# A change to a kernel

A Trainium2 kernel in Tile. Each change is traced through the code before it is run; then its result is given, and at the end why.

## The inputs

The reference program's inputs, by name, type and shape:

~~~text
x: float32 [32, 56, 56, 96]
L0_conv_w_qkv: float32 [96, 288]
L0_conv_b_qkv: float32 [288]
L0_conv_pos_embedding: float32 [13, 13]
L0_conv_w_out: float32 [96, 96]
L0_conv_b_out: float32 [96]
L0_ffn_W1: float32 [384, 96]
L0_ffn_b1: float32 [384]
L0_ffn_W2: float32 [96, 384]
L0_ffn_b2: float32 [96]
L1_conv_ln_gamma: float32 [96]
L1_conv_ln_beta: float32 [96]
L1_conv_W_expand: float32 [96, 192]
L1_conv_W_gate: float32 [96, 192]
L1_conv_A: float32 [192, 16]
L1_conv_B: float32 [192, 16]
L1_conv_C: float32 [192, 16]
L1_conv_D: float32 [192]
L1_conv_W_out: float32 [192, 96]
L1_ffn_W1: float32 [384, 96]
L1_ffn_b1: float32 [384]
L1_ffn_W2: float32 [96, 384]
L1_ffn_b2: float32 [96]
~~~

## The kernel

This version passes the check below.

~~~python
from contextlib import ExitStack
import concourse.bass as bass
import concourse.tile as tile
from concourse import mybir
from concourse.masks import make_identity
from concourse._compat import with_exitstack
F32 = mybir.dt.float32
F16 = mybir.dt.float16
F8 = mybir.dt.float8e5
I32 = mybir.dt.int32
AF = mybir.ActivationFunctionType
ALU = mybir.AluOpType
AX = mybir.AxisListType
C = 96
HW = 56
WS = 7
SH = 3
NH = 3
HD = 32
HID = 4 * C
E = 2 * C
EH = E // 2
RS = 64
UNIT = 16
NS = 16
TP = 2 * HW
G = 7
NBLK = 4
NRP = NBLK * G
NTOK = G * TP
NPAIR = 8
W2 = WS * WS
OVER = 64 - W2
HALF = NPAIR * W2
MASKED = -1.0e30
LNC_EPS = 1e-6
LNT_EPS = 1e-5
SSM_EPS = 1e-3
QSCALE = float(C) ** -0.5
SAFE = 30.0
PIPELINED = (
    "uc3:4 uc0:4 SC2:7 GA2:7 cf1:3 eg:9 SC3:7 gt1:8 eo:2 cf0:3 eg1:8 na:1 kg:10 yf:3 GA3:7 pr:2 LD:0 "
    "zf:3 ta:1 hg0:9 bf:3 ad:2 hg1:9 sf:2 ea:1 kf:3 SC1:7 GA1:7 pf:2 hg2:9 xg0:9 SC4:7 xg1:9 v:1 se:3 "
    "GA4:7 rg0:9 xg2:9 pe:3 SC0:7 q:1 ev:1 nf:2 k:1 ek:1 GA0:7 rg1:9 eq:1 tf:2 cg0:9 so:8 cg1:9 ef:2 "
    "ne:3 hf1:2 te:3 rg2:9 cg2:9 as:8 sg:8 xf1:2 yg:9 sc:1 rf1:2 xe:3 hf2:2 zg:9 r0:3 SC5:7 st2:1 "
    "ex2:1 st1:1 xf2:2 GA5:7 bg:9 ex1:1 st0:1 pu1:3 th1:3 hf0:2 xf0:2 ex0:1 uc1:3 gt0:7 pu2:3 rf2:2 "
    "pg:8 ng:8 av:1 cf2:2 pu0:3 rf0:2 eg0:7 th2:3 uc2:3 pu3:3 ST:10 sa:0 pa:0 th0:3 tg:8 rc:1 th3:3 "
    "tro:1 "
)
IN_TURN = (
    "LD:0 sa:0 pa:0 na:0 ta:0 ea:0 q:0 eq:0 k:0 ek:0 v:0 ev:0 any:0 av_any:0 rc:0 tro:0 eo:0 pr:0 ad:0 "
    "sf:0 pf:0 nf:0 tf:0 ef:0 hf0:0 xf0:0 rf0:0 cf0:0 hf1:0 xf1:0 rf1:0 cf1:0 hf2:0 xf2:0 rf2:0 cf2:0 "
    "yf:0 zf:0 bf:0 kf:0 se:0 pe:0 ne:0 te:0 xe:0 r0:0 pu0:0 th0:0 uc0:0 pu1:0 th1:0 uc1:0 pu2:0 th2:0 "
    "uc2:0 pu3:0 th3:0 uc3:0 SC0:3 GA0:3 SC1:3 GA1:3 SC2:3 GA2:3 SC3:3 GA3:3 SC4:3 GA4:3 SC5:3 GA5:3 "
    "gt0:3 eg0:3 gt1:3 eg1:3 so:3 as:3 sg:3 pg:3 ng:3 tg:3 eg:3 hg0:3 xg0:3 rg0:3 cg0:3 hg1:3 xg1:3 "
    "rg1:3 cg1:3 hg2:3 xg2:3 rg2:3 cg2:3 yg:3 zg:3 bg:3 kg:3 ST:3"
)
@with_exitstack
def kernel_body(
    ctx: ExitStack,
    tc: tile.TileContext,
    x: bass.AP,
    w_qkv: bass.AP,
    b_qkv: bass.AP,
    pos: bass.AP,
    w_out: bass.AP,
    b_out: bass.AP,
    f0_w1: bass.AP,
    f0_b1: bass.AP,
    f0_w2: bass.AP,
    f0_b2: bass.AP,
    gamma: bass.AP,
    beta: bass.AP,
    w_expand: bass.AP,
    w_gate: bass.AP,
    ssm_a: bass.AP,
    ssm_b: bass.AP,
    ssm_c: bass.AP,
    ssm_d: bass.AP,
    ssm_w_out: bass.AP,
    f1_w1: bass.AP,
    f1_b1: bass.AP,
    f1_w2: bass.AP,
    f1_b2: bass.AP,
    out: bass.AP,
):
    nc = tc.nc
    nimg = x.shape[0]
    nblocks = nimg * NBLK
    const = ctx.enter_context(tc.tile_pool(name="const", bufs=1))
    xpool = ctx.enter_context(tc.tile_pool(name="xpool", bufs=11))
    one = ctx.enter_context(tc.tile_pool(name="one", bufs=1))
    two = ctx.enter_context(tc.tile_pool(name="two", bufs=2))
    three = ctx.enter_context(tc.tile_pool(name="three", bufs=3))
    six = ctx.enter_context(tc.tile_pool(name="six", bufs=6))
    psum = ctx.enter_context(tc.tile_pool(name="psum", bufs=4, space=bass.MemoryType.PSUM))
    dram = ctx.enter_context(tc.tile_pool(name="dram", bufs=1, space=bass.MemoryType.DRAM))
    def banks(name):
        return psum.tile([128, 2, 512], F32, tag="ps", name=name)
    def block_dmas(i, t, xb):
        img, blk = i // NBLK, i % NBLK
        for wr in range(2):
            h0 = 2 * WS * blk + wr * WS + SH
            for a0, a1, r0 in ((0, min(WS, HW - h0), h0), (min(WS, HW - h0), WS, 0)):
                if a0 < a1:
                    rows = t[img, r0 : r0 + a1 - a0].rearrange("a w c -> w a c")
                    p0 = wr * HW
                    yield xb[p0 : p0 + HW - SH, a0:a1, :], rows[SH:HW]
                    yield xb[p0 + HW - SH : p0 + HW, a0:a1, :], rows[0:SH]
    xtiles = {}
    ident = const.tile([128, 128], F32, name="ident")
    make_identity(nc, ident)
    ident8 = const.tile([TP, TP], F8, name="ident8")
    nc.vector.tensor_copy(ident8, ident[0:TP, 0:TP], saturate=False)
    neg_half = const.tile([TP, G], F32, name="neg_half")
    nc.gpsimd.memset(neg_half, -0.5)
    def weights(shape, dtype, name):
        t = const.tile([128] + shape, dtype, name=name)
        nc.gpsimd.memset(t, 0.0)
        return t
    u = const.tile([128, NRP, E], F32, name="u")
    gts = [const.tile([128, NRP, E], F32, name=f"gt_{n}") for n in range(2)]
    staged = [0]
    def stage(parts, size):
        staged[0] += size
        return gts[1][0:parts].rearrange("p a b -> p (a b)")[:, staged[0] - size : staged[0]]
    wqkv = weights([3 * C], F32, "wqkv")
    nc.scalar.dma_start(wqkv[0:C, :], w_qkv)
    nc.scalar.dma_start(wqkv[C : C + 1, :], b_qkv[None, :])
    wo = weights([C], F32, "wo")
    nc.scalar.dma_start(wo[0:C, :], w_out)
    nc.scalar.dma_start(wo[C : C + 1, :], b_out[None, :])
    ffns = []
    for n, (w1, b1, w2, b2) in enumerate(((f0_w1, f0_b1, f0_w2, f0_b2), (f1_w1, f1_b1, f1_w2, f1_b2))):
        w1s = stage(128, 3 * C).rearrange("p (h c) -> p h c", h=3)
        nc.scalar.dma_start(w1s, w1.rearrange("(h p) c -> p h c", p=128))
        pt = banks(f"w1t_{n}")
        for h in range(3):
            nc.tensor.transpose(pt[0:C, 0, h * 128 : (h + 1) * 128], w1s[:, h, :], ident)
        w1q = weights([HID], F8, f"w1q_{n}")
        nc.vector.tensor_copy(w1q[0:C], pt[0:C, 0, 0:HID], saturate=False)
        w2s = stage(C, HID)
        nc.scalar.dma_start(w2s, w2)
        pt = banks(f"w2t_{n}")
        for h in range(3):
            nc.tensor.transpose(pt[:, 0, h * C : (h + 1) * C], w2s[:, h * 128 : (h + 1) * 128], ident[0:C, 0:C])
        w2q = const.tile([128, 3, C], F8, name=f"w2q_{n}")
        nc.vector.tensor_copy(w2q, pt[:, 0, 0 : 3 * C].rearrange("p (h c) -> p h c", h=3), saturate=False)
        b1s = const.tile([128, 3], F32, name=f"b1s_{n}")
        nc.scalar.dma_start(b1s, b1.rearrange("(h p) -> p h", p=128))
        b1e = const.tile([128, 3], F8, name=f"b1e_{n}")
        nc.vector.tensor_copy(b1e, b1s, saturate=False)
        b1q = const.tile([128, 3], F32, name=f"b1q_{n}")
        nc.vector.tensor_copy(b1q, b1e)
        b2s = stage(TP, C)
        nc.scalar.dma_start(b2s, b2[None, :].to_broadcast([TP, C]))
        b2e = const.tile([TP, C], F8, name=f"b2e_{n}")
        nc.vector.tensor_copy(b2e, b2s, saturate=False)
        b2q = const.tile([TP, C], F16, name=f"b2q_{n}")
        nc.vector.tensor_copy(b2q, b2e)
        ffns.append((w1q, b1q, w2q, b2q))
    gam = const.tile([C, 1], F32, name="gam")
    nc.scalar.dma_start(gam, gamma[:, None])
    bet = const.tile([C, 1], F32, name="bet")
    nc.scalar.dma_start(bet, beta[:, None])
    weg = weights([2 * E], F32, "weg")
    nc.scalar.dma_start(weg[0:C, 0:E], w_gate)
    nc.scalar.dma_start(weg[0:C, E : 2 * E], w_expand)
    wso = weights([2, C], F32, "wso")
    nc.scalar.dma_start(wso[0:C], ssm_w_out.rearrange("(h p) c -> p h c", p=C))
    cut = (WS - SH) * WS
    mask = const.tile([128, W2], F32, name="mask")
    nc.vector.memset(mask, 0.0)
    nc.vector.memset(mask[:, cut:W2], MASKED)
    low = const.tile([128, W2], F32, name="low")
    nc.vector.memset(low, 0.0)
    nc.vector.memset(low[:, 0:cut], MASKED)
    for par in range(2):
        half = mask[par * 64 : par * 64 + 64, :]
        nc.gpsimd.affine_select(
            out=half, in_=half, pattern=[[0, W2]], compare_op=ALU.is_ge, fill=0.0, base=cut - 1, channel_multiplier=-1
        )
        half = low[par * 64 : par * 64 + 64, :]
        nc.gpsimd.affine_select(
            out=half, in_=half, pattern=[[0, W2]], compare_op=ALU.is_ge, fill=0.0, base=-cut, channel_multiplier=1
        )
    nc.vector.tensor_add(mask, mask, low)
    b1 = const.tile([128, 64], F32, name="bias1")
    nc.vector.memset(b1, 0.0)
    for iy in range(WS):
        for ix in range(WS):
            for par in range(2):
                p = par * 64 + iy * WS + ix
                eng = nc.scalar if par else nc.sync
                eng.dma_start(
                    b1[p : p + 1, 0:W2].rearrange("p (a b) -> p a b", a=WS),
                    pos[None, WS - 1 - iy : 2 * WS - 1 - iy, WS - 1 - ix : 2 * WS - 1 - ix],
                )
    pt = banks("bias1T")
    for par in range(2):
        nc.tensor.matmul(
            pt[par * 64 : par * 64 + 64, 0, 0:W2], b1[0:W2, :], ident[0:W2, 0:W2], start=True, stop=True
        )
    b1T = const.tile([128, 64], F32, name="bias1T")
    nc.vector.memset(b1T, MASKED)
    for par in range(2):
        keys = slice(par * 64, par * 64 + W2)
        nc.vector.tensor_copy(b1T[keys, 0:W2], pt[keys, 0, 0:W2])
    bias = [const.tile([128, NPAIR, W2], F32, name=f"bias_{n}") for n in range(2)]
    def fill_bias(one):
        for b in bias:
            nc.vector.tensor_copy(b, one[:, None, 0:W2].to_broadcast([128, NPAIR, W2]))
        part = bias[1][:, NPAIR // 2 :, :]
        nc.vector.tensor_tensor(part, part, mask[:, None, :].to_broadcast([128, NPAIR // 2, W2]), ALU.add)
    abc = stage(C, 6 * NS).rearrange("p (n h s) -> p n h s", n=3, h=2)
    for n, src in enumerate((ssm_a, ssm_b, ssm_c)):
        nc.scalar.dma_start(abc[:, n], src.rearrange("(h p) s -> p h s", p=C))
    a_t, b_t, c_t = abc[:, 0], abc[:, 1], abc[:, 2]
    d_t = const.tile([C, 2], F32, name="ssm_d")
    nc.scalar.dma_start(d_t, ssm_d.rearrange("(h p) -> p h", p=C))
    powers = u[0:C].rearrange("p a b -> p (a b)")[:, 0 : 2 * HW * NS]
    powers = powers.rearrange("p (h t s) -> p h t s", h=2, s=NS)
    nc.gpsimd.tensor_copy(powers[:, :, 0, :], b_t)
    for t in range(1, HW):
        nc.gpsimd.tensor_tensor(powers[:, :, t, :], powers[:, :, t - 1, :], a_t, ALU.mult)
    nc.gpsimd.tensor_tensor(powers, powers, c_t[:, :, None, :].to_broadcast([C, 2, HW, NS]), ALU.mult)
    taps = stage(C, 4 * HW).rearrange("p (h t) -> p h t", h=2)
    nc.vector.memset(taps, 0.0)
    nc.vector.tensor_reduce(taps[:, :, HW:], powers, op=ALU.add, axis=AX.X)
    nc.vector.scalar_tensor_tensor(taps[:, :, HW], d_t, float(NS), taps[:, :, HW], op0=ALU.mult, op1=ALU.add)
    nc.vector.tensor_scalar_mul(taps, taps, 0.5)
    taps_d = dram.tile([E, 2 * HW], F32, name="taps_d")
    nc.sync.dma_start(taps_d.rearrange("(h p) t -> p h t", p=C), taps)
    toep = const.tile([128, E * HW + RS - HW], F32, name="toep")
    nc.gpsimd.memset(toep, 0.0)
    toep3 = toep[:, 0 : E * HW].rearrange("p (e t) -> p e t", t=HW)
    for w in range(HW):
        eng = nc.scalar if w % 2 else nc.sync
        w_in = (w + SH) % HW
        row = taps_d[None, :, HW - w_in : 2 * HW - w_in]
        eng.dma_start(toep3[w : w + 1, :, 0 : HW - SH], row[:, :, SH:HW])
        eng.dma_start(toep3[w : w + 1, :, HW - SH : HW], row[:, :, 0:SH])
    nc.sync.dma_start(toep3[RS : RS + HW, :, :], toep3[0:HW, :, :])
    def bounded():
        ones = const.tile([HD, 1], F32, name="ones")
        nc.vector.memset(ones, 1.0)
        fro = const.tile([HD, NH], F32, name="fro")
        for h in range(NH):
            pg = banks(f"gram_{h}")
            for n in range(2):
                wh = wqkv[0 : C + 1, n * C + h * HD : n * C + (h + 1) * HD]
                nc.tensor.matmul(pg[0:HD, n, 0:HD], wh, wh, start=True, stop=True)
            gq = stage(HD, HD)
            nc.vector.tensor_copy(gq, pg[0:HD, 0, 0:HD])
            nc.vector.tensor_tensor(gq, gq, pg[0:HD, 1, 0:HD], ALU.mult)
            nc.vector.tensor_reduce(fro[:, h : h + 1], gq, op=ALU.add, axis=AX.X)
        pf = banks("fro")
        nc.tensor.matmul(pf[0:1, 0, 0:NH], ones, fro, start=True, stop=True)
        top = const.tile([1, 2], F32, name="top")
        nc.vector.tensor_reduce(top[:, 0:1], pf[0:1, 0, 0:NH], op=ALU.max, axis=AX.X)
        np = (2 * WS - 1) ** 2
        p1 = const.tile([1, np], F32, name="p1")
        nc.scalar.dma_start(p1.rearrange("p (a b) -> p a b", b=2 * WS - 1), pos[None])
        nc.vector.tensor_tensor(p1, p1, p1, ALU.mult)
        nc.vector.tensor_reduce(top[:, 1:2], p1, op=ALU.max, axis=AX.X)
        limit = (SAFE / QSCALE / (C + 1)) ** 2
        nc.vector.tensor_scalar(top[:, 0:1], top[:, 0:1], limit, None, op0=ALU.is_le)
        nc.vector.tensor_scalar(top[:, 1:2], top[:, 1:2], SAFE * SAFE, None, op0=ALU.is_le)
        flag = const.tile([1, 1], I32, name="flag")
        nc.vector.tensor_tensor(flag, top[:, 0:1], top[:, 1:2], ALU.mult)
        return flag
    flag = bounded()
    xws, vs, gTs, xqs = [], [], [], []
    for n in range(2):
        xw = const.tile([128, NTOK + OVER], F32, name=f"xw_{n}")
        nc.vector.memset(xw[C:, :], 1.0)
        nc.vector.memset(xw[0:C, NTOK:], 0.0)
        xws.append(xw)
        gT = const.tile([128, 4 - n, 2, TP], F32, name=f"gT_{n}")
        nc.vector.memset(gT[C:], 0.0)
        gTs.append(gT)
        xq = const.tile([128, NTOK], F8, name=f"xq_{n}")
        nc.vector.memset(xq[C:], 0.0)
        xqs.append(xq)
        v = const.tile([128, NPAIR * NH, HD + 1], F32, name=f"v_{n}")
        nc.vector.memset(v[:, :, HD:], 1.0)
        vs.append(v)
    ot = const.tile([128, G, 2 * NPAIR, WS], F32, name="ot")
    nc.vector.memset(ot[C:], 1.0)
    qT = const.tile([C, NTOK + OVER], F32, name="qT")
    nc.vector.memset(qT[:, NTOK:], 0.0)
    kT = const.tile([C, NTOK + OVER], F32, name="kT")
    nc.vector.memset(kT[:, NTOK:], 0.0)
    pT = const.tile([128, NH, HALF + OVER], F32, name="pT")
    nc.vector.memset(pT[:, :, HALF:], 1.0)
    xs = const.tile([128, G, 3, RS], F32, name="xs")
    nc.vector.memset(xs, 0.0)
    step = {}
    held = {}
    def steps(*names):
        def enter(f):
            if len(names) == 1:
                step[names[0]] = f
            else:
                for k, n in enumerate(names):
                    step[n] = lambda i, k=k: f(i, k)
            return f
        return enter
    def layer_norm(n, scale, shift, dtype):
        @steps("s" + n)
        def _(i):
            xb = xtiles[i]
            st = two.tile([TP, G + 1, 3], F32, tag=f"st_{n}", name=f"st_{n}{i}")
            for g in range(0, G, 2):
                pair = xb[:, g : g + 2, :] if g + 1 < G else xb[:, g : g + 1, :].to_broadcast([TP, 2, C])
                nc.vector.bn_stats(st[:, g : g + 2, :].rearrange("p g s -> p (g s)"), pair.rearrange("p g c -> p c g"))
            rs = two.tile([TP, G], F32, tag=f"rs_{n}", name=f"rs_{n}{i}")
            nc.vector.tensor_scalar(rs, st[:, 0:G, 2], scale / C, shift, op0=ALU.mult, op1=ALU.add)
            held["st" + n, i] = st[:, 0:G, 1], rs
        @steps("p" + n)
        def _(i):
            rs = held["st" + n, i][1]
            nc.gpsimd.tensor_tensor(rs, rs, neg_half, ALU.pow)
        @steps("n" + n)
        def _(i):
            xb = xtiles[i]
            mean, rs = held.pop(("st" + n, i))
            xn = one.tile([TP, G, C], dtype, tag=f"xn_{n}", name=f"xn_{n}{i}")
            saturate = {"saturate": False} if dtype == F8 else {}
            for g in range(G):
                col = slice(g, g + 1)
                nc.vector.tensor_scalar(
                    xn[:, g, :], xb[:, g, :], mean[:, col], rs[:, col], op0=ALU.subtract, op1=ALU.mult, **saturate
                )
            held["xn" + n, i] = xn
        @steps("t" + n)
        def _(i):
            xn = held.pop(("xn" + n, i))
            pt = banks(f"tr_{n}{i}")
            for g in range(G):
                dst = pt[0:C, g // 4, (g % 4) * TP : (g % 4 + 1) * TP]
                if dtype == F8:
                    nc.tensor.matmul(dst, xn[:, g, :], ident8, start=True, stop=True)
                else:
                    nc.tensor.transpose(dst, xn[:, g, :], ident[0:TP, 0:TP])
            held["tr" + n, i] = [
                (g0, g1, pt[0:C, k, 0 : (g1 - g0) * TP]) for k, (g0, g1) in enumerate(((0, 4), (4, G)))
            ]
    def out_banks(name):
        po = banks(name)
        return [
            (g0, g1, po[0:TP, k, 0 : (g1 - g0) * C].rearrange("p (g c) -> p g c", c=C))
            for k, (g0, g1) in enumerate(((0, 4), (4, G)))
        ]
    def add_out(n):
        def add(i):
            xb = xtiles[i]
            for g0, g1, po in held.pop((n, i)):
                nc.vector.tensor_tensor(xb[:, g0:g1, :], po, xb[:, g0:g1, :], ALU.add)
        return add
    @steps("LD")
    def _(i):
        xb = xpool.tile([TP, G, C], F32, tag="xb", name=f"xb_{i}")
        for dst, src in block_dmas(i, x, xb):
            nc.sync.dma_start(dst, src)
        xtiles[i] = xb
    @steps("ST")
    def _(i):
        for src, dst in block_dmas(i, out, xtiles.pop(i)):
            nc.sync.dma_start(dst, src)
    layer_norm("a", 1.0, LNC_EPS, F32)
    @steps("ea")
    def _(i):
        order = xws[i % 2][0:C, 0:NTOK].rearrange("c (w a b) -> c a w b", a=WS, b=WS)
        for g0, g1, pt in held.pop(("tra", i)):
            nc.scalar.copy(order[:, g0:g1], pt.rearrange("c (a w b) -> c a w b", a=g1 - g0, b=WS))
    @steps("q", "k")
    def _(i, n):
        pq = banks(f"qk_{i}_{n}")
        for half in range(2):
            nc.tensor.matmul(
                pq[0:C, half, 0:HALF],
                wqkv[:, n * C : (n + 1) * C],
                xws[i % 2][:, half * HALF : (half + 1) * HALF],
                start=True,
                stop=True,
            )
        held["qk", i, n] = pq
    @steps("eq", "ek")
    def _(i, n):
        dst = (qT, kT)[n][:, 0:NTOK].rearrange("c (h t) -> c h t", h=2)
        nc.scalar.copy(dst, held.pop(("qk", i, n))[0:C, :, 0:HALF])
    @steps("v")
    def _(i):
        pv = banks(f"pv_{i}")
        for w in range(2 * NPAIR):
            p0, pair = (w % 2) * 64, w // 2
            nc.tensor.matmul(
                pv[p0 : p0 + 64, pair // 4, (pair % 4) * C : (pair % 4 + 1) * C],
                xws[i % 2][:, w * W2 : w * W2 + 64],
                wqkv[:, 2 * C : 3 * C],
                start=True,
                stop=True,
            )
        held["v", i] = pv
    @steps("ev")
    def _(i):
        nc.scalar.copy(
            vs[i % 2].rearrange("p (b x) d -> p b x d", b=2)[:, :, :, 0:HD],
            held.pop(("v", i))[:, :, 0 : 4 * C].rearrange("p b (x d) -> p b x d", d=HD),
        )
    def scores(i, stat, mov):
        pab, pc = banks(f"sab_{i}"), banks(f"sc_{i}")
        dst = [pab[:, 0], pab[:, 1], pc[:, 0]]
        for w in range(2 * NPAIR):
            p0, n0 = (w % 2) * 64, (w // 2) * W2
            for h in range(NH):
                hp = slice(h * HD, (h + 1) * HD)
                nc.tensor.matmul(
                    dst[h][p0 : p0 + 64, n0 : n0 + W2],
                    stat[hp, w * W2 : w * W2 + 64],
                    mov[hp, w * W2 : (w + 1) * W2],
                    start=True,
                    stop=True,
                )
        return [d[:, 0:HALF] for d in dst]
    def scaled(dst, i, ps):
        bt = bias[i % NBLK == NBLK - 1].rearrange("p w q -> p (w q)")
        nc.vector.scalar_tensor_tensor(dst, ps, QSCALE, bt, op0=ALU.mult, op1=ALU.add)
    @steps("sc")
    def _(i):
        held["s", i] = scores(i, kT, qT)
    @steps("st0", "st1", "st2")
    def _(i, h):
        scaled(pT[:, h, 0:HALF], i, held["s", i][h])
    @steps("ex0", "ex1", "ex2")
    def _(i, h):
        nc.scalar.activation(pT[:, h, 0:HALF], pT[:, h, 0:HALF], AF.Exp)
    @steps("any")
    def _(i):
        for h, ps in enumerate(scores(i, qT, kT)):
            pr = one.tile([128, HALF + OVER], F32, tag="pr", name=f"pr_{i}_{h}")
            nc.vector.memset(pr[:, HALF:], 0.0)
            pa = pr[:, 0:HALF]
            p3 = pa.rearrange("p (w k) -> p w k", k=W2)
            scaled(pa, i, ps)
            mx = two.tile([128, NPAIR], F32, tag="mx", name=f"mx_{i}_{h}")
            nc.vector.tensor_reduce(mx, p3, op=ALU.max, axis=AX.X)
            nc.vector.tensor_tensor(p3, p3, mx[:, :, None].to_broadcast([128, NPAIR, W2]), ALU.subtract)
            nc.scalar.activation(pa, pa, AF.Exp)
            pp = banks(f"pp_{i}_{h}")
            for w in range(2 * NPAIR):
                p0, n0 = (w % 2) * 64, (w // 2) * W2
                nc.tensor.matmul(
                    pp[p0 : p0 + 64, 0, n0 : n0 + W2], pr[:, n0 : n0 + 64], ident[:, p0 : p0 + W2], start=True, stop=True
                )
            nc.scalar.copy(pT[:, h, 0:HALF], pp[:, 0, 0:HALF])
    def values(i, nkeys):
        v = vs[i % 2]
        po = banks(f"av_{i}")
        for pair in range(NPAIR):
            for h in range(NH):
                for par in range(2):
                    kp = slice(par * 64, par * 64 + nkeys)
                    n0 = (pair % 4 * NH + h) * (HD + 1)
                    nc.tensor.matmul(
                        po[par * 64 : par * 64 + 64, pair // 4, n0 : n0 + HD + 1],
                        pT[kp, h, pair * W2 : pair * W2 + 64],
                        v[kp, pair * NH + h, :],
                        start=True,
                        stop=True,
                    )
        held["av", i] = po
    step["av"] = lambda i: values(i, 64)
    step["av_any"] = lambda i: values(i, W2)
    @steps("rc")
    def _(i):
        nx = 4 * NH
        po = held.pop(("av", i))[:, :, 0 : nx * (HD + 1)].rearrange("p b (x d) -> p b x d", d=HD + 1)
        sm = two.tile([128, 2, nx], F32, tag="sm", name=f"sm_{i}")
        nc.vector.reciprocal(sm, po[:, :, :, HD])
        an = one.tile([128, 2, nx, HD], F32, tag="an", name=f"an_{i}")
        nc.vector.tensor_tensor(
            an, po[:, :, :, 0:HD], sm[:, :, :, None].to_broadcast([128, 2, nx, HD]), ALU.mult
        )
        held["an", i] = an.rearrange("p b x d -> p (b x d)")
    @steps("tro")
    def _(i):
        an = held.pop(("an", i))
        pt = banks(f"tr_o{i}")
        for pair in range(NPAIR):
            nc.tensor.transpose(
                pt[0:C, pair // 4, (pair % 4) * 128 : (pair % 4 + 1) * 128], an[:, pair * C : (pair + 1) * C], ident
            )
        held["tro", i] = pt
    @steps("eo")
    def _(i):
        src = held.pop(("tro", i))[0:C].rearrange("c b (w s) -> c (b w) s", s=64)[:, :, 0:W2]
        nc.scalar.copy(ot[0:C].rearrange("c a w b -> c w a b"), src.rearrange("c w (a b) -> c w a b", b=WS))
    @steps("pr")
    def _(i):
        held["pr", i] = out_banks(f"pr_{i}")
        for g0, g1, po in held["pr", i]:
            for g in range(g0, g1):
                nc.tensor.matmul(po[:, g - g0, :], ot[:, g].rearrange("c w b -> c (w b)"), wo, start=True, stop=True)
    step["ad"] = add_out("pr")
    def feed_forward(n, layer):
        w1q, b1q, w2q, b2q = ffns[layer]
        layer_norm(n, 1.0, LNT_EPS, F8)
        @steps("e" + n)
        def _(i):
            for g0, g1, pt in held.pop(("tr" + n, i)):
                nc.scalar.copy(xqs[layer][0:C, g0 * TP : g1 * TP], pt, saturate=False)
        names = lambda c: [f"{c}{n}{hc}" for hc in range(3)]
        @steps(*names("h"))
        def _(i, hc):
            ph = banks(f"ph_{n}{i}_{hc}")
            for half in range(2):
                nc.tensor.matmul(
                    ph[:, half, 0:HALF],
                    w1q[:, hc * 128 : (hc + 1) * 128],
                    xqs[layer][:, half * HALF : (half + 1) * HALF],
                    start=True,
                    stop=True,
                )
            held["ph", n, i, hc] = ph
        @steps(*names("x"))
        def _(i, hc):
            h16 = three.tile([128, NTOK], F16, tag="h16", name=f"h16_{n}{i}_{hc}")
            nc.scalar.copy(h16.rearrange("p (h t) -> p h t", h=2), held.pop(("ph", n, i, hc))[:, :, 0:HALF])
            held["h16", n, i, hc] = h16
        @steps(*names("r"))
        def _(i, hc):
            h16 = held["h16", n, i, hc]
            nc.vector.tensor_scalar(h16, h16, b1q[:, hc : hc + 1], 0.0, op0=ALU.add, op1=ALU.max)
        @steps(*names("c"))
        def _(i, hc):
            hq = six.tile([128, NTOK], F8, tag="hq", name=f"hq_{n}{i}_{hc}")
            eng = nc.gpsimd if hc == 1 else nc.vector
            eng.tensor_copy(hq, held.pop(("h16", n, i, hc)), saturate=False)
            held["hq", n, i, hc] = hq
        @steps("y" + n)
        def _(i):
            hq = [held.pop(("hq", n, i, hc)) for hc in range(3)]
            held["py", n, i] = out_banks(f"py_{n}{i}")
            for g0, g1, po in held["py", n, i]:
                for g in range(g0, g1):
                    for hc in range(3):
                        nc.tensor.matmul(
                            po[:, g - g0, :],
                            hq[hc][:, g * TP : (g + 1) * TP],
                            w2q[:, hc, :],
                            start=(hc == 0),
                            stop=(hc == 2),
                        )
        @steps("z" + n)
        def _(i):
            y16 = one.tile([TP, G, C], F16, tag="y16", name=f"y16_{n}{i}")
            for g0, g1, po in held.pop(("py", n, i)):
                nc.scalar.copy(y16[:, g0:g1], po)
            held["y16", n, i] = y16
        @steps("b" + n)
        def _(i):
            y16 = held["y16", n, i]
            nc.vector.tensor_tensor(y16, y16, b2q[:, None, :].to_broadcast([TP, G, C]), ALU.add)
        @steps("k" + n)
        def _(i):
            nc.gpsimd.tensor_tensor(xtiles[i], xtiles[i], held.pop(("y16", n, i)), ALU.add)
    feed_forward("f", 0)
    layer_norm("e", 1.0 + SSM_EPS, SSM_EPS * LNC_EPS, F32)
    @steps("xe")
    def _(i):
        for g0, g1, pt in held.pop(("tre", i)):
            nc.scalar.activation(
                xs[0:C, g0:g1, 0:2, 0:HW],
                pt.rearrange("c (g r w) -> c g r w", r=2, w=HW),
                AF.Identity,
                bias=bet,
                scale=gam,
            )
    @steps("r0")
    def _(i):
        nc.gpsimd.tensor_copy(xs[0:C, :, 2, 0:HW], xs[0:C, :, 0, 0:HW])
    def rows_of(i, j):
        return (i % NBLK) * G + 2 * j, min(2, G - 2 * j)
    @steps("pu0", "pu1", "pu2", "pu3")
    def _(i, j):
        pu = banks(f"pu_{i}_{j}")
        for g in range(rows_of(i, j)[1]):
            rows = xs[:, 2 * j + g].rearrange("c r w -> c (r w)")
            nc.tensor.matmul(pu[:, g, 0 : E + EH], rows[:, 0:128], weg[:, 0 : E + EH], start=True, stop=True)
            nc.tensor.matmul(pu[:, g, E + EH : 2 * E], rows[:, RS:], weg[:, E + EH :], start=True, stop=True)
        held["pu", i, j] = pu
    @steps("th0", "th1", "th2", "th3")
    def _(i, j):
        rp, n = rows_of(i, j)
        gt = gts[i // NBLK % 2]
        nc.scalar.activation(gt[:, rp : rp + n, :], held["pu", i, j][:, 0:n, 0:E], AF.Tanh, scale=0.5)
    @steps("uc0", "uc1", "uc2", "uc3")
    def _(i, j):
        rp, n = rows_of(i, j)
        nc.vector.tensor_copy(u[:, rp : rp + n, :], held["pu", i, j][:, 0:n, E : 2 * E])
    @steps("SC0", "SC1", "SC2", "SC3", "SC4", "SC5")
    def _(n, s):
        py = banks(f"scan_{n}_{s}")
        for e in range(UNIT):
            for p in range(2):
                for eh in range(2):
                    ch = eh * EH + s * UNIT + e
                    o0 = (1 - p if eh else p) * RS
                    nc.tensor.matmul(
                        py[o0 : o0 + RS, eh, e * NRP : (e + 1) * NRP],
                        toep[p * RS : (p + 1) * RS, ch * HW : ch * HW + RS],
                        u[p * RS : (p + 1) * RS, :, ch],
                        start=True,
                        stop=True,
                    )
        held["scan", n, s] = py
    @steps("GA0", "GA1", "GA2", "GA3", "GA4", "GA5")
    def _(n, s):
        py = held.pop(("scan", n, s))
        for eh in range(2):
            e0 = eh * EH + s * UNIT
            part = gts[n % 2][:, :, e0 : e0 + UNIT]
            nc.vector.scalar_tensor_tensor(
                part,
                part,
                1.0,
                py[:, eh, 0 : UNIT * NRP].rearrange("p (e q) -> p q e", q=NRP),
                op0=ALU.add,
                op1=ALU.mult,
            )
    halves = ((0, 4), (4, G))
    @steps("gt0", "gt1")
    def _(i, k):
        g0, g1 = halves[k]
        pt = banks(f"gt_{i}_{k}")
        for g in range(g0, g1):
            for eh in range(2):
                s = (g - g0) * 2 + eh
                nc.tensor.transpose(
                    pt[0:C, s // 4, (s % 4) * 128 : (s % 4 + 1) * 128],
                    gts[i // NBLK % 2][:, (i % NBLK) * G + g, eh * EH : (eh + 1) * EH],
                    ident,
                )
        held["gt", i, k] = pt
    @steps("eg0", "eg1")
    def _(i, k):
        n = 4 * (halves[k][1] - halves[k][0])
        nc.scalar.copy(
            gTs[k][0:C].rearrange("c g h (r w) -> c (g h r) w", w=HW)[:, 0:n],
            held.pop(("gt", i, k))[0:C].rearrange("c b (s w) -> c (b s) w", w=RS)[:, 0:n, 0:HW],
        )
    @steps("so")
    def _(i):
        held["so", i] = out_banks(f"so_{i}")
        for gT, (g0, g1, po) in zip(gTs, held["so", i]):
            for g in range(g0, g1):
                for eh in range(2):
                    nc.tensor.matmul(
                        po[:, g - g0, :], gT[:, g - g0, eh, :], wso[:, eh, :], start=(eh == 0), stop=(eh == 1)
                    )
    step["as"] = add_out("so")
    feed_forward("g", 1)
    def pipeline(table):
        entries = [(n, int(lag)) for n, lag in (e.split(":") for e in table.split())]
        for t in range(nblocks + 1 + max(lag for _, lag in entries)):
            for name, lag in entries:
                i = t - lag
                if name[0:2] in ("SC", "GA"):
                    if i % NBLK == 0 and 0 <= i < nblocks:
                        step[name](i // NBLK)
                elif 0 <= i < nblocks:
                    step[name](i)
        order = mybir.DependencyInfo(mybir.DependencyClass.NoSync, mybir.DependencyReason.DATA)
        last = {}
        for ins in nc.cur_bb.bb.instructions:
            if ins.engine in last:
                tc.add_manual_dep(ins, last[ins.engine], order, reason="order of the steps")
            last[ins.engine] = ins.name
    safe = nc.values_load(flag[0:1, 0:1], min_val=0, max_val=1)
    with tc.If(safe > 0) as branch:
        fill_bias(b1T)
        pipeline(PIPELINED)
    with branch.Else():
        fill_bias(b1)
        pipeline(IN_TURN)
_INS = [
    "x",
    "L0_conv_w_qkv",
    "L0_conv_b_qkv",
    "L0_conv_pos_embedding",
    "L0_conv_w_out",
    "L0_conv_b_out",
    "L0_ffn_W1",
    "L0_ffn_b1",
    "L0_ffn_W2",
    "L0_ffn_b2",
    "L1_conv_ln_gamma",
    "L1_conv_ln_beta",
    "L1_conv_W_expand",
    "L1_conv_W_gate",
    "L1_conv_A",
    "L1_conv_B",
    "L1_conv_C",
    "L1_conv_D",
    "L1_conv_W_out",
    "L1_ffn_W1",
    "L1_ffn_b1",
    "L1_ffn_W2",
    "L1_ffn_b2",
]
def kernel(**inputs):
    import numpy as _np
    import concourse.bacc as _bacc
    import concourse.tile as _tile
    from concourse import mybir as _mybir
    from concourse.bass_utils import run_bass_kernel_spmd as _run
    nc = _bacc.Bacc("TRN2", target_bir_lowering=False, num_devices=1)
    arrays, args = {}, []
    for name in _INS:
        a = _np.ascontiguousarray(inputs[name])
        arrays[f"in_{name}_dram"] = a
        args.append(nc.dram_tensor(f"in_{name}_dram", a.shape, _mybir.dt.from_np(a.dtype), kind="ExternalInput").ap())
    shape = inputs["x"].shape
    args.append(nc.dram_tensor("out_0_dram", shape, _mybir.dt.float32, kind="ExternalOutput").ap())
    with _tile.TileContext(nc) as tc:
        kernel_body(tc, *args)
    r = _run(nc, [arrays], core_ids=[0])
    return r.results[0]["out_0_dram"]
~~~

## The check

Each version is built for the chip and then run in the instruction-level simulator with its race detector on. The run must end, and the outputs must be finite and agree with the reference within bounds. A version can fail by a data race, a semaphore race, a deadlock, NaN or inf, wrong values, a read of memory that it has not written, or a refusal by the build. The simulator fills memory that was never written with NaN and refuses most reads of bytes that still belong to an earlier tile. Tile gives a tile its slot at its first write; tiles of one tag take their slots in the order in which the code first writes them, while other ready work may be reordered; a deadlock over slots is found when the kernel is built.

## Change 1, to the kernel above

~~~diff
--- before.py
+++ after.py
@@ -108,139 +108,46 @@
                     yield xb[p0 : p0 + HW - SH, a0:a1, :], rows[SH:HW]
                     yield xb[p0 + HW - SH : p0 + HW, a0:a1, :], rows[0:SH]
     xtiles = {}
-    ident = const.tile([128, 128], F32, name="ident")
+    toep = const.tile([128, RS * E], F32, name="toep")
+    used = [HW * E]
+    def tail(size):
+        used[0] += size
+        return toep[:, used[0] - size : used[0]]
+    nc.gpsimd.memset(toep[:, HW * E :], 0.0)
+    wqkv = tail(3 * C)
+    wo = tail(C)
+    weg = tail(2 * E)
+    wso = tail(2 * C).rearrange("p (h c) -> p h c", h=2)
+    ident = tail(128)
+    mask = tail(W2)
+    low = tail(W2)
+    flip = tail(64)
+    b1r = tail(64)
     make_identity(nc, ident)
+    nc.gpsimd.affine_select(
+        out=flip[0:W2, 0:W2],
+        in_=flip[0:W2, 0:W2],
+        pattern=[[1, W2]],
+        compare_op=ALU.not_equal,
+        fill=1.0,
+        base=1 - W2,
+        channel_multiplier=1,
+    )
+    neg_half = const.tile([TP, G], F32, name="neg_half")
+    nc.gpsimd.memset(neg_half, -0.5)
     ident8 = const.tile([TP, TP], F8, name="ident8")
     nc.vector.tensor_copy(ident8, ident[0:TP, 0:TP], saturate=False)
-    neg_half = const.tile([TP, G], F32, name="neg_half")
-    nc.gpsimd.memset(neg_half, -0.5)
-    def weights(shape, dtype, name):
-        t = const.tile([128] + shape, dtype, name=name)
-        nc.gpsimd.memset(t, 0.0)
-        return t
+    nc.scalar.dma_start(wqkv[0:C, :], w_qkv)
+    nc.scalar.dma_start(wqkv[C : C + 1, :], b_qkv[None, :])
+    np = (2 * WS - 1) ** 2
+    p1 = tail(np)[0:1]
+    nc.sync.dma_start(p1.rearrange("p (a b) -> p a b", b=2 * WS - 1), pos[None])
     u = const.tile([128, NRP, E], F32, name="u")
     gts = [const.tile([128, NRP, E], F32, name=f"gt_{n}") for n in range(2)]
     staged = [0]
     def stage(parts, size):
         staged[0] += size
         return gts[1][0:parts].rearrange("p a b -> p (a b)")[:, staged[0] - size : staged[0]]
-    wqkv = weights([3 * C], F32, "wqkv")
-    nc.scalar.dma_start(wqkv[0:C, :], w_qkv)
-    nc.scalar.dma_start(wqkv[C : C + 1, :], b_qkv[None, :])
-    wo = weights([C], F32, "wo")
-    nc.scalar.dma_start(wo[0:C, :], w_out)
-    nc.scalar.dma_start(wo[C : C + 1, :], b_out[None, :])
-    ffns = []
-    for n, (w1, b1, w2, b2) in enumerate(((f0_w1, f0_b1, f0_w2, f0_b2), (f1_w1, f1_b1, f1_w2, f1_b2))):
-        w1s = stage(128, 3 * C).rearrange("p (h c) -> p h c", h=3)
-        nc.scalar.dma_start(w1s, w1.rearrange("(h p) c -> p h c", p=128))
-        pt = banks(f"w1t_{n}")
-        for h in range(3):
-            nc.tensor.transpose(pt[0:C, 0, h * 128 : (h + 1) * 128], w1s[:, h, :], ident)
-        w1q = weights([HID], F8, f"w1q_{n}")
-        nc.vector.tensor_copy(w1q[0:C], pt[0:C, 0, 0:HID], saturate=False)
-        w2s = stage(C, HID)
-        nc.scalar.dma_start(w2s, w2)
-        pt = banks(f"w2t_{n}")
-        for h in range(3):
-            nc.tensor.transpose(pt[:, 0, h * C : (h + 1) * C], w2s[:, h * 128 : (h + 1) * 128], ident[0:C, 0:C])
-        w2q = const.tile([128, 3, C], F8, name=f"w2q_{n}")
-        nc.vector.tensor_copy(w2q, pt[:, 0, 0 : 3 * C].rearrange("p (h c) -> p h c", h=3), saturate=False)
-        b1s = const.tile([128, 3], F32, name=f"b1s_{n}")
-        nc.scalar.dma_start(b1s, b1.rearrange("(h p) -> p h", p=128))
-        b1e = const.tile([128, 3], F8, name=f"b1e_{n}")
-        nc.vector.tensor_copy(b1e, b1s, saturate=False)
-        b1q = const.tile([128, 3], F32, name=f"b1q_{n}")
-        nc.vector.tensor_copy(b1q, b1e)
-        b2s = stage(TP, C)
-        nc.scalar.dma_start(b2s, b2[None, :].to_broadcast([TP, C]))
-        b2e = const.tile([TP, C], F8, name=f"b2e_{n}")
-        nc.vector.tensor_copy(b2e, b2s, saturate=False)
-        b2q = const.tile([TP, C], F16, name=f"b2q_{n}")
-        nc.vector.tensor_copy(b2q, b2e)
-        ffns.append((w1q, b1q, w2q, b2q))
-    gam = const.tile([C, 1], F32, name="gam")
-    nc.scalar.dma_start(gam, gamma[:, None])
-    bet = const.tile([C, 1], F32, name="bet")
-    nc.scalar.dma_start(bet, beta[:, None])
-    weg = weights([2 * E], F32, "weg")
-    nc.scalar.dma_start(weg[0:C, 0:E], w_gate)
-    nc.scalar.dma_start(weg[0:C, E : 2 * E], w_expand)
-    wso = weights([2, C], F32, "wso")
-    nc.scalar.dma_start(wso[0:C], ssm_w_out.rearrange("(h p) c -> p h c", p=C))
-    cut = (WS - SH) * WS
-    mask = const.tile([128, W2], F32, name="mask")
-    nc.vector.memset(mask, 0.0)
-    nc.vector.memset(mask[:, cut:W2], MASKED)
-    low = const.tile([128, W2], F32, name="low")
-    nc.vector.memset(low, 0.0)
-    nc.vector.memset(low[:, 0:cut], MASKED)
-    for par in range(2):
-        half = mask[par * 64 : par * 64 + 64, :]
-        nc.gpsimd.affine_select(
-            out=half, in_=half, pattern=[[0, W2]], compare_op=ALU.is_ge, fill=0.0, base=cut - 1, channel_multiplier=-1
-        )
-        half = low[par * 64 : par * 64 + 64, :]
-        nc.gpsimd.affine_select(
-            out=half, in_=half, pattern=[[0, W2]], compare_op=ALU.is_ge, fill=0.0, base=-cut, channel_multiplier=1
-        )
-    nc.vector.tensor_add(mask, mask, low)
-    b1 = const.tile([128, 64], F32, name="bias1")
-    nc.vector.memset(b1, 0.0)
-    for iy in range(WS):
-        for ix in range(WS):
-            for par in range(2):
-                p = par * 64 + iy * WS + ix
-                eng = nc.scalar if par else nc.sync
-                eng.dma_start(
-                    b1[p : p + 1, 0:W2].rearrange("p (a b) -> p a b", a=WS),
-                    pos[None, WS - 1 - iy : 2 * WS - 1 - iy, WS - 1 - ix : 2 * WS - 1 - ix],
-                )
-    pt = banks("bias1T")
-    for par in range(2):
-        nc.tensor.matmul(
-            pt[par * 64 : par * 64 + 64, 0, 0:W2], b1[0:W2, :], ident[0:W2, 0:W2], start=True, stop=True
-        )
-    b1T = const.tile([128, 64], F32, name="bias1T")
-    nc.vector.memset(b1T, MASKED)
-    for par in range(2):
-        keys = slice(par * 64, par * 64 + W2)
-        nc.vector.tensor_copy(b1T[keys, 0:W2], pt[keys, 0, 0:W2])
-    bias = [const.tile([128, NPAIR, W2], F32, name=f"bias_{n}") for n in range(2)]
-    def fill_bias(one):
-        for b in bias:
-            nc.vector.tensor_copy(b, one[:, None, 0:W2].to_broadcast([128, NPAIR, W2]))
-        part = bias[1][:, NPAIR // 2 :, :]
-        nc.vector.tensor_tensor(part, part, mask[:, None, :].to_broadcast([128, NPAIR // 2, W2]), ALU.add)
-    abc = stage(C, 6 * NS).rearrange("p (n h s) -> p n h s", n=3, h=2)
-    for n, src in enumerate((ssm_a, ssm_b, ssm_c)):
-        nc.scalar.dma_start(abc[:, n], src.rearrange("(h p) s -> p h s", p=C))
-    a_t, b_t, c_t = abc[:, 0], abc[:, 1], abc[:, 2]
-    d_t = const.tile([C, 2], F32, name="ssm_d")
-    nc.scalar.dma_start(d_t, ssm_d.rearrange("(h p) -> p h", p=C))
-    powers = u[0:C].rearrange("p a b -> p (a b)")[:, 0 : 2 * HW * NS]
-    powers = powers.rearrange("p (h t s) -> p h t s", h=2, s=NS)
-    nc.gpsimd.tensor_copy(powers[:, :, 0, :], b_t)
-    for t in range(1, HW):
-        nc.gpsimd.tensor_tensor(powers[:, :, t, :], powers[:, :, t - 1, :], a_t, ALU.mult)
-    nc.gpsimd.tensor_tensor(powers, powers, c_t[:, :, None, :].to_broadcast([C, 2, HW, NS]), ALU.mult)
-    taps = stage(C, 4 * HW).rearrange("p (h t) -> p h t", h=2)
-    nc.vector.memset(taps, 0.0)
-    nc.vector.tensor_reduce(taps[:, :, HW:], powers, op=ALU.add, axis=AX.X)
-    nc.vector.scalar_tensor_tensor(taps[:, :, HW], d_t, float(NS), taps[:, :, HW], op0=ALU.mult, op1=ALU.add)
-    nc.vector.tensor_scalar_mul(taps, taps, 0.5)
-    taps_d = dram.tile([E, 2 * HW], F32, name="taps_d")
-    nc.sync.dma_start(taps_d.rearrange("(h p) t -> p h t", p=C), taps)
-    toep = const.tile([128, E * HW + RS - HW], F32, name="toep")
-    nc.gpsimd.memset(toep, 0.0)
-    toep3 = toep[:, 0 : E * HW].rearrange("p (e t) -> p e t", t=HW)
-    for w in range(HW):
-        eng = nc.scalar if w % 2 else nc.sync
-        w_in = (w + SH) % HW
-        row = taps_d[None, :, HW - w_in : 2 * HW - w_in]
-        eng.dma_start(toep3[w : w + 1, :, 0 : HW - SH], row[:, :, SH:HW])
-        eng.dma_start(toep3[w : w + 1, :, HW - SH : HW], row[:, :, 0:SH])
-    nc.sync.dma_start(toep3[RS : RS + HW, :, :], toep3[0:HW, :, :])
     def bounded():
         ones = const.tile([HD, 1], F32, name="ones")
         nc.vector.memset(ones, 1.0)
@@ -258,9 +165,6 @@
         nc.tensor.matmul(pf[0:1, 0, 0:NH], ones, fro, start=True, stop=True)
         top = const.tile([1, 2], F32, name="top")
         nc.vector.tensor_reduce(top[:, 0:1], pf[0:1, 0, 0:NH], op=ALU.max, axis=AX.X)
-        np = (2 * WS - 1) ** 2
-        p1 = const.tile([1, np], F32, name="p1")
-        nc.scalar.dma_start(p1.rearrange("p (a b) -> p a b", b=2 * WS - 1), pos[None])
         nc.vector.tensor_tensor(p1, p1, p1, ALU.mult)
         nc.vector.tensor_reduce(top[:, 1:2], p1, op=ALU.max, axis=AX.X)
         limit = (SAFE / QSCALE / (C + 1)) ** 2
@@ -270,6 +174,137 @@
         nc.vector.tensor_tensor(flag, top[:, 0:1], top[:, 1:2], ALU.mult)
         return flag
     flag = bounded()
+    abc = stage(C, 6 * NS).rearrange("p (n h s) -> p n h s", n=3, h=2)
+    for n, src in enumerate((ssm_a, ssm_b, ssm_c)):
+        nc.sync.dma_start(abc[:, n], src.rearrange("(h p) s -> p h s", p=C))
+    a_t, b_t, c_t = abc[:, 0], abc[:, 1], abc[:, 2]
+    d_t = const.tile([C, 2], F32, name="ssm_d")
+    nc.sync.dma_start(d_t, ssm_d.rearrange("(h p) -> p h", p=C))
+    powers = u[0:C].rearrange("p a b -> p (a b)")[:, 0 : 2 * HW * NS]
+    powers = powers.rearrange("p (h t s) -> p h t s", h=2, s=NS)
+    nc.vector.tensor_copy(powers[:, :, 0, :], b_t)
+    n = 1
+    while n < HW:
+        more = min(n, HW - n)
+        nc.vector.tensor_tensor(
+            powers[:, :, n : n + more, :],
+            powers[:, :, 0:more, :],
+            a_t[:, :, None, :].to_broadcast([C, 2, more, NS]),
+            ALU.mult,
+        )
+        n *= 2
+        if n < HW:
+            nc.vector.tensor_tensor(a_t, a_t, a_t, ALU.mult)
+    nc.vector.tensor_tensor(powers, powers, c_t[:, :, None, :].to_broadcast([C, 2, HW, NS]), ALU.mult)
+    taps = stage(C, 4 * HW).rearrange("p (h t) -> p h t", h=2)
+    nc.vector.memset(taps, 0.0)
+    nc.vector.tensor_reduce(taps[:, :, HW:], powers, op=ALU.add, axis=AX.X)
+    nc.vector.scalar_tensor_tensor(taps[:, :, HW], d_t, float(NS), taps[:, :, HW], op0=ALU.mult, op1=ALU.add)
+    nc.vector.tensor_scalar_mul(taps, taps, 0.5)
+    pt = banks("tapsT")
+    for h in range(2):
+        nc.tensor.transpose(pt[0 : 2 * HW, 0, h * C : (h + 1) * C], taps[:, h, :], ident[0:C, 0:C])
+    taps_t = stage(2 * HW, E)
+    nc.vector.tensor_copy(taps_t, pt[0 : 2 * HW, 0, 0:E])
+    taps_d = dram.tile([HW, 2 * HW, E], F32, name="taps_d")
+    nc.gpsimd.memset(toep[:, 0 : HW * E], 0.0)
+    def fill_toep():
+        nc.sync.dma_start(
+            taps_d.rearrange("w j e -> j w e"), taps_t[:, None, :].to_broadcast([2 * HW, HW, E])
+        )
+        src = taps_d[:, :, :]
+        for half in (0, RS):
+            for w0, w1 in ((0, 48), (48, HW - SH), (HW - SH, HW)):
+                for t0, t1 in ((0, HW - SH), (HW - SH, HW)):
+                    w_in, w_out = (w0 + SH) % HW, (t0 + SH) % HW
+                    first = w_in * 2 * HW + HW - w_in + w_out
+                    nc.sync.dma_start(
+                        toep[half + w0 : half + w1, t0 * E : t1 * E],
+                        bass.AP(
+                            tensor=src.tensor,
+                            offset=src.offset + first * E,
+                            ap=[[(2 * HW - 1) * E, w1 - w0], [1, (t1 - t0) * E]],
+                        ),
+                    )
+    cut = (WS - SH) * WS
+    nc.vector.memset(mask[:, cut:W2], MASKED)
+    nc.vector.memset(low[:, 0:cut], MASKED)
+    for par in range(2):
+        half = mask[par * 64 : par * 64 + 64, :]
+        nc.gpsimd.affine_select(
+            out=half, in_=half, pattern=[[0, W2]], compare_op=ALU.is_ge, fill=0.0, base=cut - 1, channel_multiplier=-1
+        )
+        half = low[par * 64 : par * 64 + 64, :]
+        nc.gpsimd.affine_select(
+            out=half, in_=half, pattern=[[0, W2]], compare_op=ALU.is_ge, fill=0.0, base=-cut, channel_multiplier=1
+        )
+    nc.vector.tensor_add(mask, mask, low)
+    for iy in range(WS):
+        nc.sync.dma_start(
+            b1r[iy * WS : (iy + 1) * WS, 0:W2].rearrange("p (a b) -> p a b", a=WS),
+            bass.AP(
+                tensor=pos.tensor,
+                offset=pos.offset + iy * (2 * WS - 1),
+                ap=[[1, WS], [2 * WS - 1, WS], [1, WS]],
+            ),
+        )
+    pt = banks("bias1")
+    for par in range(2):
+        keys = slice(par * 64, par * 64 + 64)
+        nc.tensor.matmul(pt[keys, 0, 0:W2], b1r[0:W2, :], flip[0:W2, 0:W2], start=True, stop=True)
+        nc.tensor.matmul(pt[keys, 1, 0:W2], flip[0:W2, :], b1r[0:W2, 0:W2], start=True, stop=True)
+    b1 = const.tile([128, W2], F32, name="bias1")
+    nc.vector.tensor_copy(b1, pt[:, 1, 0:W2])
+    b1T = const.tile([128, W2], F32, name="bias1T")
+    nc.vector.memset(b1T, MASKED)
+    for par in range(2):
+        keys = slice(par * 64, par * 64 + W2)
+        nc.vector.tensor_copy(b1T[keys, :], pt[keys, 0, 0:W2])
+    bias = [const.tile([128, NPAIR, W2], F32, name=f"bias_{n}") for n in range(2)]
+    def fill_bias(one):
+        for b in bias:
+            nc.vector.tensor_copy(b, one[:, None, :].to_broadcast([128, NPAIR, W2]))
+        part = bias[1][:, NPAIR // 2 :, :]
+        nc.vector.tensor_tensor(part, part, mask[:, None, :].to_broadcast([128, NPAIR // 2, W2]), ALU.add)
+    nc.scalar.dma_start(wo[0:C, :], w_out)
+    nc.scalar.dma_start(wo[C : C + 1, :], b_out[None, :])
+    ffns = []
+    for n, (w1, b1_, w2, b2_) in enumerate(((f0_w1, f0_b1, f0_w2, f0_b2), (f1_w1, f1_b1, f1_w2, f1_b2))):
+        w1s = stage(128, 3 * C).rearrange("p (h c) -> p h c", h=3)
+        nc.scalar.dma_start(w1s, w1.rearrange("(h p) c -> p h c", p=128))
+        pt = banks(f"w1t_{n}")
+        for h in range(3):
+            nc.tensor.transpose(pt[0:C, 0, h * 128 : (h + 1) * 128], w1s[:, h, :], ident)
+        w1q = const.tile([128, HID], F8, name=f"w1q_{n}")
+        nc.gpsimd.memset(w1q, 0.0)
+        nc.vector.tensor_copy(w1q[0:C], pt[0:C, 0, 0:HID], saturate=False)
+        w2s = stage(C, HID)
+        nc.scalar.dma_start(w2s, w2)
+        pt = banks(f"w2t_{n}")
+        for h in range(3):
+            nc.tensor.transpose(pt[:, 0, h * C : (h + 1) * C], w2s[:, h * 128 : (h + 1) * 128], ident[0:C, 0:C])
+        w2q = const.tile([128, 3, C], F8, name=f"w2q_{n}")
+        nc.vector.tensor_copy(w2q, pt[:, 0, 0 : 3 * C].rearrange("p (h c) -> p h c", h=3), saturate=False)
+        b1s = const.tile([128, 3], F32, name=f"b1s_{n}")
+        nc.scalar.dma_start(b1s, b1_.rearrange("(h p) -> p h", p=128))
+        b1e = const.tile([128, 3], F8, name=f"b1e_{n}")
+        nc.vector.tensor_copy(b1e, b1s, saturate=False)
+        b1q = const.tile([128, 3], F32, name=f"b1q_{n}")
+        nc.vector.tensor_copy(b1q, b1e)
+        b2s = stage(TP, C)
+        nc.scalar.dma_start(b2s, b2_[None, :].to_broadcast([TP, C]))
+        b2e = const.tile([TP, C], F8, name=f"b2e_{n}")
+        nc.vector.tensor_copy(b2e, b2s, saturate=False)
+        b2q = const.tile([TP, C], F16, name=f"b2q_{n}")
+        nc.vector.tensor_copy(b2q, b2e)
+        ffns.append((w1q, b1q, w2q, b2q))
+    gam = const.tile([C, 1], F32, name="gam")
+    nc.scalar.dma_start(gam, gamma[:, None])
+    bet = const.tile([C, 1], F32, name="bet")
+    nc.scalar.dma_start(bet, beta[:, None])
+    nc.scalar.dma_start(weg[0:C, 0:E], w_gate)
+    nc.scalar.dma_start(weg[0:C, E : 2 * E], w_expand)
+    nc.scalar.dma_start(wso[0:C], ssm_w_out.rearrange("(h p) c -> p h c", p=C))
     xws, vs, gTs, xqs = [], [], [], []
     for n in range(2):
         xw = const.tile([128, NTOK + OVER], F32, name=f"xw_{n}")
@@ -439,8 +474,8 @@
     @steps("any")
     def _(i):
         for h, ps in enumerate(scores(i, qT, kT)):
-            pr = one.tile([128, HALF + OVER], F32, tag="pr", name=f"pr_{i}_{h}")
-            nc.vector.memset(pr[:, HALF:], 0.0)
+            pr = one.tile([128, 8 * C], F32, tag="an", name=f"pr_{i}_{h}")
+            nc.vector.memset(pr[:, HALF : HALF + OVER], 0.0)
             pa = pr[:, 0:HALF]
             p3 = pa.rearrange("p (w k) -> p w k", k=W2)
             scaled(pa, i, ps)
@@ -610,7 +645,7 @@
                     o0 = (1 - p if eh else p) * RS
                     nc.tensor.matmul(
                         py[o0 : o0 + RS, eh, e * NRP : (e + 1) * NRP],
-                        toep[p * RS : (p + 1) * RS, ch * HW : ch * HW + RS],
+                        toep[p * RS : (p + 1) * RS, 0 : RS * E].rearrange("w (t e) -> w t e", e=E)[:, :, ch],
                         u[p * RS : (p + 1) * RS, :, ch],
                         start=True,
                         stop=True,
@@ -665,6 +700,8 @@
     def pipeline(table):
         entries = [(n, int(lag)) for n, lag in (e.split(":") for e in table.split())]
         for t in range(nblocks + 1 + max(lag for _, lag in entries)):
+            if t == 2:
+                fill_toep()
             for name, lag in entries:
                 i = t - lag
                 if name[0:2] in ("SC", "GA"):
~~~

### Trace

1. Hunks in order.
- Setup head: `toep` becomes `[128, RS * E]`. `tail()` carves `wqkv, wo, weg, wso, ident, mask, low, flip, b1r, p1` from columns at and above `HW * E`. One gpsimd memset zeroes that tail, and an `affine_select` builds `flip`.
- `bounded()` moves earlier and `p1` loads on sync.
- Power table: doubling on vector, then taps transposed into `taps_t` (staged in `gts[1]`). `taps_d` becomes `[HW, 2*HW, E]` and `fill_toep` is new.
- Bias: `b1r` loaded by 7 DMAs, four matmuls into `banks("bias1")`, `b1`/`b1T` now 49 wide.
- FFN weights move later, and `w1q` gets its own memset.
- `any`: `pr` takes tag `an`, shape `[128, 8*C]`.
- Scan: stationary operand becomes a stride-E view. `pipeline` calls `fill_toep()` at t == 2.

2. Does the tail fit? `RS*E` = 12288 and `HW*E` = 10752, so 1536 floats are free. The uses are 288+96+384+192+128+49+49+64+64+169 = 1483, which fits. Space: `toep` grows from 43040 to 49152 bytes, +6112. Removed are `ident` 512, `wqkv` 1152, `wo` 384, `weg` 1536, `wso` 768, `mask` and `low` 392, `p1` 676, the `pr` tag 1628, and about 120 from the bias tiles: 7168. The net is a small shrink even before padding.

3. Who writes the tail before its reads? `nc.gpsimd.memset(toep[:, HW * E :], 0.0)` covers all 128 partitions and precedes every carve's use. `wqkv` rows 97..127 stay zero against the ones in `xw[C:]`; `wo`, `weg` and `wso` keep zero padding as well. `mask` and `low` lost their own memset to 0.0, and the tail memset replaces it. `w1q` keeps a zero fill through its new memset, before its vector copy of rows 0:C.

4. `flip`: the affine value is `p + j - 48`. `not_equal` keeps the zero and the fill is 1 at p + j = 48, so this is the anti-diagonal. Columns 49..63 stay zero.

5. Bias values. The DMA puts pos[iy+a, ix+b] in b1r row iy*7+ix; the largest source index is 78+6+78+6 = 168, the last of 169. The old b1[p] was pos[6-iy+a, 6-ix+b], which is b1r[48-p]. Bank 1: sum over k of flip[k,m]*b1r[k,n] = b1r[48-m,n] for m<49, else 0. This equals the old b1, zero rows included. Bank 0: sum over k of b1r[k,m]*flip[k,n] = b1r[48-n,m], the transpose. All four matmuls have `start=True`, each in its own bank and quadrant pair (partitions 0..63 or 64..127), and none accumulates, so no `has_written` clear can hurt. `b1` copies 128 written rows; `b1T` keeps MASKED on rows 49..63.

6. Powers. n=1: powers[1] = powers[0]*a, then a becomes a². n=2: rows 2..3 = rows 0..1 times a². Middle, n=8: rows 8..15 with a⁸. Last, n=32: more = 24, rows 32..55 = rows 0..23 times a³²; n becomes 64 and a is not squared again. Sources and destination do not overlap. The operands have three free dims and lie in SBUF, all starting at partition 0, so the two-input quadrant hazard of the Trainium skill's VectorE page does not arise.

7. Taps. Two transposes of `[96,112]` give `pt[0:112, 0, 0:192]`, within one bank of 512 floats. Staged floats in `gts[1]`: 96 + 96 + 224 + 192 + 1536 = 2144, of 5376. `powers` takes 1792 floats of `u`.

8. Toeplitz addresses. The old value was taps[e, HW - w_in + w_out]. `taps_d` holds 56 copies, and copy w_in row j sits at w_in*112 + j. `first` = w_in*112 + 56 - w_in + w_out matches, and the partition step 111*E equals one more w_in. First piece: w0=0, w_in=3, w_out=3, first = 336+56 = 392; row 0, t=0 reads j=56, the old index 56-3+3. Middle piece: w0=48, w_in=51..55, t=0..52; the row w_in=51 reads j from 56-51+3 = 8. Last piece: w0=53, w_in=0, t0=53, w_out=0: first = 56. For w_in=0, w_out=55, j=111, the last row of its copy. Each run stays inside its copy. Destination steps go through dim 0 only, so the SBUF partition rule holds. The write DMA's destination names each DRAM element once; only its source repeats.

9. Ordering of the fill. Does the read of `taps_d` wait for its write? Both use the same sync queue, which the Trainium skill's DMA page says is not enough. The `bass.AP` names `src.tensor` of the tile, so Tile sees a read of the tensor just written and sets the semaphore. The builder's tracking code for a hand-built pattern is not printed; some risk remains. Does anything overwrite `taps_t` first? `gts[1]` is first written by `th` for i=4: at t=7 in PIPELINED, at t=4 in IN_TURN. Both follow t=2 and wait on the read. Scans begin at t=7 and t=3, after the fill. The loop always reaches t=2, since the largest lags are 10 and 3. The SP order chain places the fill between loads, and its only waits are on setup work or earlier instructions: no cycle.

10. Could tail data poison the scan? The stationary view takes t = 0..63, and t = 56..63 reads the carves, including -1e30 from `mask` and `low`. These are output rows o0+56..o0+63 only. Input rows 56..63 of `u` are zero because `xs` is zero there, and toep rows 56..63 are finite from the memsets and weight loads. Junk stays near 1e30 times `u`, far below 3.4e38. The gate multiplies it by at most 2. After the `gt` transpose `eg` keeps only `0:HW`. The next tanh overwrites all rows. No NaN and no leak.

11. Is the strided view legal? K = 64, M = 64, SBUF, partitions from dim 0, step 192 elements, within 16 bits. Partition starts 0 and 64 are unchanged, and so are the output banks.

12. `pr` in tag `an`, one slot: IN_TURN runs `any, av_any, rc, tro`. pr_h0..h2 are each finished before the next first write, then `an` is written and read by `tro` before the next block's `pr`. Reads reach 343+64 = 407 = HALF+OVER, all written. No cycle.

13. Names: the FFN loop uses `b1_`, so `b1` still means the bias for `fill_bias(b1)`. `p1` is visible to `bounded` as a closure, and its name is not rebound there.

14. Weighing: no fault was found. The riskiest new access is the hand-built read of `taps_d`, closed in addresses by `first = w_in * 2 * HW + HW - w_in + w_out` and in order by `tensor=src.tensor`. The scan's read of the tail is next, closed by `[..., 0:HW]` in `eg`. The forecast is a pass, with leftover risk in the builder's handling of the hand-built pattern.

Verdict before the run: it passes the check (chance of passing: 83 in 100).

### Result

The version passed the check. It also gave the right result on a Trainium2 chip.

## Why change 1 passed

A near version was refused by the build:

~~~text
ValueError: Not enough space for pool "six" with 4.6875 kb per partition, max_allocated=0 in MemoryType.SB. There was 2.8125 kb per partition left
  Pool allocated at kernel.py:95
  line 758, in kernel: kernel_body(tc, *args)
~~~

From that version to this one (the hunks that bear on the fault; 2 others are left out):

~~~diff
--- before.py
+++ after.py
@@ -109,5 +109,5 @@
                     yield xb[p0 + HW - SH : p0 + HW, a0:a1, :], rows[0:SH]
     xtiles = {}
-    toep = const.tile([128, HW * E + 9 * E], F32, name="toep")
+    toep = const.tile([128, RS * E], F32, name="toep")
     used = [HW * E]
     def tail(size):
@@ -141,5 +141,5 @@
     nc.scalar.dma_start(wqkv[C : C + 1, :], b_qkv[None, :])
     np = (2 * WS - 1) ** 2
-    p1 = const.tile([1, np], F32, name="p1")
+    p1 = tail(np)[0:1]
     nc.sync.dma_start(p1.rearrange("p (a b) -> p a b", b=2 * WS - 1), pos[None])
     u = const.tile([128, NRP, E], F32, name="u")
@@ -470,6 +475,6 @@
     def _(i):
         for h, ps in enumerate(scores(i, qT, kT)):
-            pr = one.tile([128, HALF + OVER], F32, tag="pr", name=f"pr_{i}_{h}")
-            nc.vector.memset(pr[:, HALF:], 0.0)
+            pr = one.tile([128, 8 * C], F32, tag="an", name=f"pr_{i}_{h}")
+            nc.vector.memset(pr[:, HALF : HALF + OVER], 0.0)
             pa = pr[:, 0:HALF]
             p3 = pa.rearrange("p (w k) -> p w k", k=W2)
~~~

Space decided this case. The message says pool "six" needs 4.6875 kb (4800 bytes) with 2.8125 kb (2880) left, so the near version was 1920 bytes short. 4800 is six slots of 800, and `hq` holds 784 one-byte values, which matches the 32-byte padding of the Tile notes.

Three edits free SBUF:
- `toep` goes from `HW * E + 9 * E` (49920 bytes) to `RS * E` (49152), which frees 768.
- `p1 = tail(np)[0:1]` drops a 676-byte tile, 704 padded.
- `pr` under `tag="an"` drops a 1628-byte slot, 1632 padded. `8 * C` is 768 floats, exactly the size of `an`, so that slot does not grow.

Together they free 3104 bytes, leaving about 1184 after the shortfall. The first two give only 1472, so the shared tag is needed. Alone it gives 1632, which is also too little.

The smaller tail still holds everything: 1483 of 1536 floats. Sharing is safe in order too, since `IN_TURN` finishes `any` before `rc` writes `an`, and `tro` reads it before the next block.

`taps_d` is in DRAM and takes no SBUF. The near version was refused by the build, so nothing in its two unprinted hunks was tested by a run.

The trace in hindsight. Step 2 decided it: 6112 bytes added to `toep` against 7168 removed, so 1056 less than the passing kernel before padding. Step 12 covers the shared slot that the fit depends on. Step 9 rests on unprinted builder tracking for the hand-built read of `taps_d`. The simulator's race check and the right result on the chip support the order. Step 10 assumes a modest size of `u` beside the -1e30 columns, and the pass with finite outputs settles that for these inputs. Step 14 ranks the DRAM read as riskiest, although the near version broke on space.

To carry over. When a change packs constants into one tile's tail or moves a scratch tile to another tag, total the padded bytes freed and added per partition, and check that the shared tag's largest tile does not grow and that its users do not overlap in time.
